# A change to a kernel

A Trainium2 kernel in Tile. Each change is traced through the code before it is run; then its result is given, and at the end why.

## The inputs

From the reference program:

~~~python
kernel_name = 'mk_macaron_d1_jaxref_r4_e87e2b'
~~~

The reference program's inputs, by name, type and shape:

~~~text
L0_attn_x: float32 [16, 512, 256]
L0_attn_Wq: float32 [256, 1024]
L0_attn_bq: float32 [1024]
L0_attn_Wkv: float32 [256, 2048]
L0_attn_bkv: float32 [2048]
L0_attn_Wo: float32 [1024, 256]
L0_attn_bo: float32 [256]
L0_ffn_slot_query: float32 [1, 16, 256]
L0_ffn_d_Wq: float32 [256, 256]
L0_ffn_d_Wk: float32 [256, 256]
L0_ffn_d_Wv: float32 [256, 256]
L0_ffn_d_Wo: float32 [256, 256]
L0_ffn_d_bq: float32 [256]
L0_ffn_d_bk: float32 [256]
L0_ffn_d_bv: float32 [256]
L0_ffn_d_bo: float32 [256]
L0_ffn_c_Wq: float32 [256, 256]
L0_ffn_c_Wk: float32 [256, 256]
L0_ffn_c_Wv: float32 [256, 256]
L0_ffn_c_Wo: float32 [256, 256]
L0_ffn_c_bq: float32 [256]
L0_ffn_c_bk: float32 [256]
L0_ffn_c_bv: float32 [256]
L0_ffn_c_bo: float32 [256]
L0_ffn_e_ln_g: float32 [16, 256]
L0_ffn_e_ln_b: float32 [16, 256]
L0_ffn_e_W1: float32 [16, 256, 1024]
L0_ffn_e_b1: float32 [16, 1024]
L0_ffn_e_Wg: float32 [16, 256, 1024]
L0_ffn_e_bg: float32 [16, 1024]
L0_ffn_e_W2: float32 [16, 1024, 256]
L0_ffn_e_b2: float32 [16, 256]
~~~

## The kernel

This version passes the check below.

~~~python
import math
from contextlib import ExitStack
import concourse.bass as bass
import concourse.tile as tile
from concourse import mybir
from concourse.masks import make_identity
from concourse._compat import with_exitstack
F32 = mybir.dt.float32
AF = mybir.ActivationFunctionType
ALU = mybir.AluOpType
AX = mybir.AxisListType
PSUM = bass.MemoryType.PSUM
P = 128
NB, S, D = 16, 512, 256
NT = S // P
NC = D // P
GB = 4
PB = 2
FH, DH = 16, 16
NS = 16
F = 1024
NF = F // P
NQ = 4
QW = F // NQ
NL = QW // P
R = P // NQ
EW = NC * F
EARLY, BUFS = 7, 11
AH, DQ = 16, 64
HG = 4
NHG = AH // HG
EPS = 1e-5
NEG = -1.0e30
BIG = 3.0e38
R_CBQ, R_CBK, R_CBV, R_B2, R_BQ, R_BK, R_BV, R_ALL = 0, 2, 4, 6, 38, 46, 54, 62
@with_exitstack
def macaron_kernel(ctx: ExitStack, tc: tile.TileContext, a: dict, out: bass.AP):
    nc = tc.nc
    ctx.enter_context(tc.manual_schedule(engines={mybir.EngineType.PE}))
    const = ctx.enter_context(tc.tile_pool(name="const", bufs=1))
    resident = ctx.enter_context(tc.tile_pool(name="resident", bufs=1))
    small = ctx.enter_context(tc.tile_pool(name="small", bufs=4))
    psum = ctx.enter_context(tc.tile_pool(name="psum", bufs=8, space=PSUM))
    def ps(name):
        return psum.tile([P, 512], F32, tag="b", name=name, bufs=8)
    def place(b, name):
        return resident.tile([P, NT * D], F32, tag=f"r{b}", name=f"{name}{b}")
    def by_token(t):
        return t.rearrange("p (t d) -> p t d", t=NT)
    def by_width(t):
        return t.rearrange("p (c s) -> p c s", c=NC)
    xin = a["attn_x"].rearrange("b (t p) d -> b p t d", p=P)
    xout = out.rearrange("b (t p) d -> b p t d", p=P)
    xs = [by_token(place(b, "x")) for b in range(NB)]
    def chunks(t, src, eng):
        eng.dma_start(t, src.rearrange("(c p) f -> p c f", p=P))
        return t
    ident = const.tile([P, P], F32, tag="ident", name="ident")
    make_identity(nc, ident)
    eps = const.tile([P, 1], F32, tag="eps", name="eps")
    nc.gpsimd.memset(eps, EPS)
    own = const.tile([P, P // DH], F32, tag="own", name="own")
    nc.gpsimd.memset(own, 1.0)
    nc.gpsimd.affine_select(out=own, in_=own, compare_op=ALU.is_ge, fill=0.0, base=0,
                            pattern=[[-DH, P // DH]], channel_multiplier=1)
    nc.gpsimd.affine_select(out=own, in_=own, compare_op=ALU.is_ge, fill=0.0, base=DH - 1,
                            pattern=[[DH, P // DH]], channel_multiplier=-1)
    dcol = const.tile([P, 3 * NC], F32, tag="dcol", name="dcol")
    qk = const.tile([P, NC, FH * NS], F32, tag="qk", name="qk")
    sbias = const.tile([P, NC], F32, tag="sbias", name="sbias")
    bcol = const.tile([P, R_ALL], F32, tag="bcol", name="bcol")
    b1g = const.tile([P, 2, NS, NF], F32, tag="b1g", name="b1g")
    with tc.tile_pool(name="setup", bufs=1) as su:
        for t in range(NT):
            nc.sync.dma_start(xs[0][:, t, :], xin[0][:, t, :])
        sq = su.tile([NS, D], F32, tag="sq", name="sq")
        nc.scalar.dma_start(sq, a["slot_query"][0])
        d_wq = chunks(su.tile([P, NC, D], F32, tag="d_wq", name="d_wq"), a["d_Wq"], nc.sync)
        d_wk = chunks(su.tile([P, NC, D], F32, tag="d_wk", name="d_wk"), a["d_Wk"], nc.sync)
        drow = su.tile([3 * NC, P], F32, tag="drow", name="drow")
        for r, nm in enumerate(("d_bq", "d_bk", "d_bv")):
            nc.scalar.dma_start(drow[r * NC:(r + 1) * NC, :], a[nm].rearrange("(c p) -> c p", p=P))
        for b in range(1, NB):
            nc.sync.dma_start(xs[b], xin[b])
        pt = ps("p_sqT")
        for c in range(NC):
            nc.tensor.transpose(pt[:, c * NS:(c + 1) * NS], sq[:, c * P:(c + 1) * P], ident[:NS, :NS])
        nc.tensor.transpose(pt[:, 2 * NS:2 * NS + 3 * NC], drow, ident[:3 * NC, :3 * NC])
        sqT = su.tile([P, NC, NS], F32, tag="sqT", name="sqT")
        nc.vector.tensor_copy(sqT.rearrange("p c q -> p (c q)"), pt[:, :NC * NS])
        nc.vector.tensor_copy(dcol, pt[:, 2 * NS:2 * NS + 3 * NC])
        d_wkT = su.tile([P, NC, D], F32, tag="d_wkT", name="d_wkT")
        pw = ps("p_wkT")
        for c in range(NC):
            for k in range(NC):
                nc.tensor.transpose(pw[:, c * D + k * P:c * D + (k + 1) * P], d_wk[:, k, c * P:(c + 1) * P], ident)
        nc.scalar.copy(d_wkT.rearrange("p c d -> p (c d)"), pw)
        qT = su.tile([P, NC, NS], F32, tag="qT", name="qT")
        qbd = su.tile([P, NC, P], F32, tag="qbd", name="qbd")
        pq = ps("p_q")
        for c in range(NC):
            for k in range(NC):
                nc.tensor.matmul(pq[:, c * NS:(c + 1) * NS], d_wq[:, k, c * P:(c + 1) * P], sqT[:, k, :],
                                 start=(k == 0), stop=(k == NC - 1))
            nc.vector.tensor_scalar(qT[:, c, :], pq[:, c * NS:(c + 1) * NS], dcol[:, c:c + 1],
                                    1.0 / math.sqrt(DH), ALU.add, ALU.mult)
            nc.vector.tensor_tensor(
                qbd[:, c, :].rearrange("p (h q) -> p h q", q=NS),
                qT[:, c, :].unsqueeze(1).to_broadcast([P, P // DH, NS]),
                own.unsqueeze(2).to_broadcast([P, P // DH, NS]), ALU.mult)
        pk = ps("p_qk")
        for k in range(NC):
            for c in range(NC):
                nc.tensor.matmul(pk[:, k * FH * NS + c * P:k * FH * NS + (c + 1) * P],
                                 d_wkT[:, c, k * P:(k + 1) * P], qbd[:, c, :], start=True, stop=True)
        nc.vector.tensor_copy(qk.rearrange("p k q -> p (k q)"), pk)
        pb = ps("p_sb")
        for c in range(NC):
            nc.tensor.matmul(pb[:, c:c + 1], qbd[:, c, :], dcol[:, NC + c:NC + c + 1], start=True, stop=True)
        nc.vector.tensor_copy(sbias, pb[:, :NC])
    causal = const.tile([P, S], F32, tag="causal", name="causal")
    nc.gpsimd.memset(causal, 0.0)
    nc.gpsimd.affine_select(out=causal, in_=causal, compare_op=ALU.is_ge, fill=NEG, base=S - P,
                            pattern=[[-1, S]], channel_multiplier=1)
    def more_constants(su):
        brow = su.tile([R_ALL, P], F32, tag="brow", name="brow", bufs=1)
        for r, nm in ((R_CBQ, "c_bq"), (R_CBK, "c_bk"), (R_CBV, "c_bv")):
            nc.sync.dma_start(brow[r:r + NC, :], a[nm].rearrange("(c p) -> c p", p=P))
        nc.sync.dma_start(brow[R_B2:R_B2 + NS * NC, :], a["e_b2"].rearrange("e (c p) -> (e c) p", p=P))
        for r, src in ((R_BQ, a["attn_bq"]), (R_BK, a["attn_bkv"][0:AH * DQ])):
            for u in range(2):
                nc.sync.dma_start(
                    brow[r + u * NHG:r + (u + 1) * NHG, :].rearrange("g (j i) -> g j i", j=HG),
                    src.rearrange("(g j u i) -> g u j i", g=NHG, j=HG, u=2)[:, u])
        nc.sync.dma_start(brow[R_BV:R_ALL, :], a["attn_bkv"][AH * DQ:].rearrange("(c p) -> c p", p=P))
        brs = []
        for k, nm in enumerate(("e_b1", "e_bg")):
            br = su.tile([NS * NQ, QW], F32, tag=f"br{k}", name=f"br{k}", bufs=1)
            nc.sync.dma_start(br, a[nm].rearrange("e (q i) -> (e q) i", q=NQ))
            brs.append(br)
        def pieces():
            pt = ps("p_bcol")
            nc.tensor.transpose(pt[:, :R_ALL], brow, ident[:R_ALL, :R_ALL])
            nc.vector.tensor_copy(bcol, pt[:, :R_ALL])
            pt = ps("p_b1g")
            n = NS * NQ
            for k, br in enumerate(brs):
                for l in range(NL):
                    i = k * NL + l
                    nc.tensor.transpose(pt[:, i * n:(i + 1) * n], br.rearrange("r (p l) -> r l p", l=NL)[:, l],
                                        ident[:n, :n])
                    nc.vector.tensor_copy(b1g[:, k].rearrange("p e (l q) -> p l e q", l=NL)[:, l],
                                          pt[:, i * n:(i + 1) * n].rearrange("p (e q) -> p e q", q=NQ))
        return pieces
    mvs, rstds = {}, {}
    def token_stats(b, t):
        g = b // PB
        if b % PB == 0 and t == 0:
            mvs[g] = small.tile([P, PB * NT, 2], F32, tag=f"mv{g}", name=f"mv{g}", bufs=2)
        st = small.tile([P, 6], F32, tag="bnst", name=f"bnst{b}_{t}")
        nc.vector.bn_stats(st, xs[b][:, t, :])
        nc.vector.bn_aggr(mvs[g][:, (b % PB) * NT + t, :], st)
    def inverse_std(dst, var, n, name):
        std = small.tile([P, n], F32, tag=f"std{n}", name=f"std_{name}")
        nc.scalar.activation(std, var, AF.Sqrt, bias=eps)
        nc.vector.reciprocal(dst, std)
    def pair_stats(g):
        for b in range(g * PB, (g + 1) * PB):
            for t in range(NT):
                token_stats(b, t)
    def pair_rstd(g, parts=1):
        rstds[g] = small.tile([P, PB * NT], F32, tag=f"rstd{g}", name=f"rstd{g}", bufs=1)
        n = PB * NT // parts
        for i in range(parts):
            inverse_std(rstds[g][:, i * n:(i + 1) * n], mvs[g][:, i * n:(i + 1) * n, 1], n, f"g{g}_{i}")
    def normalized(pool, b, bufs):
        h = pool.tile([P, NT, D], F32, tag="h", name=f"h{b}", bufs=bufs)
        for t in range(NT):
            i = (b % PB) * NT + t
            nc.vector.tensor_scalar(h[:, t, :], xs[b][:, t, :], mvs[b // PB][:, i, 0:1],
                                    rstds[b // PB][:, i:i + 1], ALU.subtract, ALU.mult)
        return h
    def width_first(h, b, hT, c):
        pt = ps(f"p_hT{b}_{c}")
        for t in range(NT):
            nc.tensor.transpose(pt[:, t * P:(t + 1) * P], h[:, t, c * P:(c + 1) * P], ident)
        if c == 0:
            nc.scalar.copy(hT[:, c, :], pt)
        else:
            nc.vector.tensor_copy(hT[:, c, :], pt)
    def ffn(n, last, ahead=None, then=None):
        with ExitStack() as es:
            fs = es.enter_context(tc.tile_pool(name=f"ffn{n}", bufs=1))
            kT = fs.tile([P, NC, NB, NS], F32, tag="kT", name="kT")
            vT = fs.tile([P, NC, NB, NS], F32, tag="vT", name="vT")
            c_wo = fs.tile([P, NC, D], F32, tag="c_wo", name="c_wo")
            cbo = fs.tile([P, D], F32, tag="cbo", name="cbo")
            hTs = {}
            with tc.tile_pool(name=f"early{n}", bufs=1) as ew, tc.tile_pool(name=f"slots{n}", bufs=1) as ss:
                w = {nm: ss.tile([P, NC, D], F32, tag=nm, name=nm) for nm in ("c_Wk", "c_Wv", "c_Wq", "d_Wo")}
                d_wv = ss.tile([P, NC, D], F32, tag="d_wv", name="d_wv")
                wvm = ss.tile([P, 2, NC, D], F32, tag="wvm", name="wvm")
                nc.scalar.dma_start(d_wv, a["d_Wv"].rearrange("(c p) f -> p c f", p=P))
                nc.gpsimd.memset(wvm, 0.0)
                for par in range(2):
                    for c in range(NC):
                        nc.gpsimd.tensor_copy(
                            wvm[:, par, c].rearrange("p (g two d) -> p g two d", two=2, d=DH)[:, :, par],
                            d_wv[:, c].rearrange("p (g two d) -> p g two d", two=2, d=DH)[:, :, par])
                rows = {}
                for nm, src in (("sqbo", a["slot_query"][0].unsqueeze(0).to_broadcast([P // NS, NS, D])),
                                ("dbo", a["d_bo"].partition_broadcast(P)),
                                ("ln_g", a["e_ln_g"].unsqueeze(0).to_broadcast([P // NS, NS, D])),
                                ("ln_b", a["e_ln_b"].unsqueeze(0).to_broadcast([P // NS, NS, D]))):
                    rows[nm] = ss.tile([P, D], F32, tag=nm, name=nm)
                    nc.sync.dma_start(rows[nm], src)
                for nm in w:
                    nc.sync.dma_start(w[nm], a[nm].rearrange("(c p) f -> p c f", p=P))
                nc.sync.dma_start(c_wo, a["c_Wo"].rearrange("(c p) f -> p c f", p=P))
                nc.sync.dma_start(cbo, a["c_bo"].partition_broadcast(P))
                nc.vector.tensor_scalar_mul(cbo, cbo, 0.5 / FH)
                nc.vector.tensor_tensor(rows["sqbo"], rows["sqbo"], rows["dbo"], ALU.add)
                load = Experts(ew)
                slots_and_experts(n, ss, load, w, wvm, rows, hTs, kT, vT)
            if ahead is not None:
                ahead()
            with tc.tile_pool(name=f"comb{n}", bufs=2) as cp:
                combine(n, cp, hTs, kT, vT, c_wo, cbo, last)
                if then is not None:
                    then()
    class Experts:
        def __init__(self, early):
            self.early, self.late, self.tiles, self.n = early, None, {}, 0
        def more(self, count=1):
            for _ in range(count):
                i, self.n = self.n, self.n + 1
                if i >= 3 * NS:
                    return
                e, k = divmod(i, 3)
                at = i if i < EARLY else i % BUFS
                pool = self.early if at < EARLY else self.late
                t = pool.tile([P, EW], F32, tag=f"w{at}", name=f"w{e}_{k}")
                src = a[("e_W1", "e_Wg", "e_W2")[k]][e]
                if k < 2:
                    nc.sync.dma_start(t, src.rearrange("(p c) f -> p (c f)", c=NC))
                    self.tiles[i] = t.rearrange("p (c f) -> p c f", c=NC)
                else:
                    nc.sync.dma_start(t.rearrange("p (q r) -> p q r", q=NQ),
                                      src.rearrange("(q p l) d -> p q (l d)", q=NQ, l=NL))
                    self.tiles[i] = t.rearrange("p (q l d) -> p q l d", q=NQ, l=NL)
        def of(self, e, k):
            while self.n <= 3 * e + k:
                self.more()
            return self.tiles[3 * e + k]
    def slots_and_experts(n, ss, load, w, wvm, rows, hTs, kT, vT):
        moT = ss.tile([P, NC, NB * NS], F32, tag="moT", name="moT")
        o = ss.tile([P, 2, D], F32, tag="o", name="o")
        oT = ss.tile([P, NC, NS, NB], F32, tag="oT", name="oT")
        hET = ss.tile([P, NC, NS + 1, NB], F32, tag="hET", name="hET")
        nc.gpsimd.memset(hET[:, :, NS, :], 0.0)
        def half_of_slots(m):
            po = ps(f"p_o{m}")
            for c in range(NC):
                nc.tensor.matmul(po[:, :D], moT[:, c, m * P:(m + 1) * P], w["d_Wo"][:, c, :],
                                 start=(c == 0), stop=(c == NC - 1))
            om = o[:, m, :]
            nc.vector.tensor_tensor(om, po[:, :D], rows["sqbo"], ALU.add)
            st = small.tile([P, 6], F32, tag="bnst", name=f"bnstE{m}")
            mv = small.tile([P, 2], F32, tag="mvE", name=f"mvE{m}")
            rs = small.tile([P, 1], F32, tag="rsE", name=f"rsE{m}")
            nc.vector.bn_stats(st, om)
            nc.vector.bn_aggr(mv, st)
            inverse_std(rs, mv[:, 1:2], 1, f"e{m}")
            hE = ss.tile([P, D], F32, tag="hE", name=f"hE{m}")
            nc.vector.tensor_scalar(hE, om, mv[:, 0:1], rs, ALU.subtract, ALU.mult)
            nc.vector.tensor_tensor(hE, hE, rows["ln_g"], ALU.mult)
            nc.vector.tensor_tensor(hE, hE, rows["ln_b"], ALU.add)
            def turned():
                pt = ps(f"p_oT{m}")
                for c in range(NC):
                    nc.tensor.transpose(pt[:, c * P:(c + 1) * P], om[:, c * P:(c + 1) * P], ident)
                for c in range(NC):
                    nc.tensor.transpose(pt[:, (NC + c) * P:(NC + c + 1) * P],
                                        hE.rearrange("p (i c) -> p c i", c=NC)[:, c], ident)
                nb = P // NS
                for c in range(NC):
                    nc.vector.tensor_copy(
                        hET[:, c, :NS, m * nb:(m + 1) * nb].rearrange("p e b -> p b e"),
                        pt[:, (NC + c) * P:(NC + c + 1) * P].rearrange("p (b e) -> p b e", e=NS))
                for c in range(NC):
                    b2 = bcol[:, R_B2:R_B2 + NS * NC].rearrange("p (e c) -> p c e", c=NC)[:, c]
                    nc.vector.tensor_tensor(
                        oT[:, c, :, m * nb:(m + 1) * nb].rearrange("p e b -> p b e"),
                        pt[:, c * P:(c + 1) * P].rearrange("p (b e) -> p b e", e=NS),
                        b2.unsqueeze(1).to_broadcast([P, nb, NS]), ALU.add)
            return turned
        def queries(b):
            pqs = []
            for c in range(NC):
                pq = ps(f"p_cq{b}_{c}")
                for k in range(NC):
                    nc.tensor.matmul(pq, w["c_Wq"][:, k, c * P:(c + 1) * P], hTs[b][:, k, :],
                                     start=(k == 0), stop=(k == NC - 1))
                pqs.append(pq)
            qT = by_width(place(b, f"cq{n}_"))
            for c in range(NC):
                bias = bcol[:, R_CBQ + c:R_CBQ + c + 1]
                if c == 0:
                    nc.scalar.activation(qT[:, c, :], pqs[c], AF.Identity, bias=bias)
                else:
                    nc.vector.tensor_scalar(qT[:, c, :], pqs[c], bias, 1.0, ALU.add, ALU.mult)
            hTs[b] = qT
        with tc.tile_pool(name=f"disp{n}", bufs=2) as dp:
            hs, ats, zT = {}, {}, None
            constants = more_constants(dp) if n == 0 else None
            tail = None
            load.more(EARLY)
            def norm(b):
                if b >= NB:
                    return
                if b % PB == 0:
                    pair_rstd(b // PB, PB if n == 0 and b == 0 else 1)
                hs[b] = normalized(dp, b, 4)
                if n == 0 and b % PB == 0 and b + PB < NB:
                    pair_stats(b // PB + 1)
            if n == 0:
                pair_stats(0)
            norm(0)
            norm(1)
            for i in range(NB + 2):
                if i < NB:
                    hTs[i] = by_width(place(i, f"hT{n}_"))
                    for c in range(NC):
                        width_first(hs[i], i, hTs[i], c)
                if i > 2:
                    atT = weights_transposed(dp, i - 2, ats.pop(i - 2))
                if 0 <= i - 1 < NB:
                    ats[i - 1] = slot_weights(dp, i - 1, hTs[i - 1])
                if i == 2:
                    atT = weights_transposed(dp, 0, ats.pop(0))
                if i == 5 and n == 0:
                    constants()
                if i > 0:
                    norm(i + 1)
                if i >= 2:
                    b = i - 2
                    if b % GB == 0:
                        if b > 0:
                            gathered(b // GB - 1, zT, moT, wvm)
                        zT = dp.tile([P, NC, FH, GB, NS], F32, tag="zT", name=f"zT{b}", bufs=1)
                    slot_sums(b, zT, hs.pop(b), atT)
                    if b == NB // 2:
                        tail = half_of_slots(0)
                    if b == NB // 2 + 1:
                        tail()
            queries(0)
            gathered(NB // GB - 1, zT, moT, wvm)
            queries(1)
            tail = half_of_slots(1)
        with tc.tile_pool(name=f"late{n}", bufs=1) as lw, tc.tile_pool(name=f"exp{n}", bufs=2) as ep:
            load.late = lw
            load.more(BUFS - EARLY)
            queries(2)
            queries(3)
            tail()
            experts(ep, load, w, hET, oT, kT, vT, [lambda b=b: queries(b) for b in range(4, NB)])
    def slot_weights(dp, b, hT):
        at = dp.tile([P, NC, S], F32, tag="at", name=f"at{b}")
        rsum = small.tile([P, NC], F32, tag="rsum", name=f"rsum{b}")
        mx = small.tile([P, NC], F32, tag="nmx", name=f"nmx{b}")
        for c in range(NC):
            psc = ps(f"p_ds{b}_{c}")
            for k in range(NC):
                nc.tensor.matmul(psc, qk[:, k, c * P:(c + 1) * P], hT[:, k, :], start=(k == 0), stop=(k == NC - 1))
            nc.vector.tensor_reduce(mx[:, c:c + 1], psc, AX.X, ALU.max)
            nc.gpsimd.tensor_tensor(mx[:, c:c + 1], mx[:, c:c + 1], sbias[:, c:c + 1], ALU.add)
            nc.gpsimd.tensor_tensor(mx[:, c:c + 1], sbias[:, c:c + 1], mx[:, c:c + 1], ALU.subtract)
            nc.scalar.activation(at[:, c, :], psc, AF.Exp, bias=mx[:, c:c + 1], accum_out=rsum[:, c:c + 1])
        rinv = small.tile([P, NC], F32, tag="rinv", name=f"rinv{b}")
        nc.vector.reciprocal(rinv, rsum)
        for c in range(NC):
            nc.gpsimd.tensor_scalar(at[:, c, :], at[:, c, :], rinv[:, c:c + 1], 1.0, ALU.mult, ALU.mult)
        return at
    def weights_transposed(dp, b, at):
        atT = dp.tile([P, NT, FH * NS], F32, tag="atT", name=f"atT{b}", bufs=1)
        for t0 in range(0, NT, 2):
            pt = ps(f"p_atT{b}_{t0}")
            for t in range(2):
                for c in range(NC):
                    nc.tensor.transpose(pt[:, t * 256 + c * P:t * 256 + (c + 1) * P],
                                        at[:, c, (t0 + t) * P:(t0 + t + 1) * P], ident)
            dst = atT[:, t0:t0 + 2, :].rearrange("p t q -> p (t q)")
            if t0 == 0:
                nc.scalar.copy(dst, pt)
            else:
                nc.vector.tensor_copy(dst, pt)
        return atT
    def slot_sums(b, zT, h, atT):
        pz = ps(f"p_z{b}")
        for c in range(NC):
            for t in range(NT):
                nc.tensor.matmul(pz[:, c * 256:(c + 1) * 256], h[:, t, c * P:(c + 1) * P], atT[:, t, :],
                                 start=(t == 0), stop=(t == NT - 1))
        nc.vector.tensor_copy(zT[:, :, :, b % GB, :], pz.rearrange("p (c h q) -> p c h q", c=NC, h=FH))
    def gathered(g, zT, moT, wvm):
        w = GB * NS
        pm = ps(f"p_mo{g}")
        for m in range(NC):
            for par in range(2):
                for c in range(NC):
                    for q in range(NQ):
                        h = m * (FH // 2) + q * 2 + par
                        nc.tensor.matmul(pm[q * R:(q + 1) * R, m * w:(m + 1) * w],
                                         wvm[:, par, c, m * P + q * R:m * P + (q + 1) * R],
                                         zT[:, c, h].rearrange("p b q -> p (b q)"),
                                         start=(par == 0 and c == 0), stop=(par == 1 and c == NC - 1))
        for m in range(NC):
            nc.vector.tensor_scalar(moT[:, m, g * w:(g + 1) * w], pm[:, m * w:(m + 1) * w],
                                    dcol[:, 2 * NC + m:2 * NC + m + 1], 1.0, ALU.add, ALU.mult)
    def experts(ep, load, w, hET, oT, kT, vT, fillers):
        o2T = ep.tile([P, NC, NS, NB], F32, tag="o2T", name="o2T", bufs=1)
        ugs = []
        for i in range(2):
            ug = ep.tile([P, NL, NQ, R], F32, tag=f"ug{i}", name=f"ug{i}", bufs=1)
            nc.gpsimd.memset(ug, 0.0)
            ugs.append(ug)
        pus, raws, ys = {}, {}, {}
        def hidden(e, k):
            if k == 0:
                pus[e] = ps(f"p_u{e}")
            wk = load.of(e, k)
            for c in range(NC):
                for q in range(NQ):
                    nc.tensor.matmul(pus[e][q * R:(q + 1) * R, k * QW:(k + 1) * QW],
                                     hET[:, c, e:e + 2, :].rearrange("p e b -> p (e b)"),
                                     wk[:, c, q * QW:(q + 1) * QW], start=(c == 0), stop=(c == NC - 1))
            if k == 1:
                raws[e] = ep.tile([P, 2, P, NL], F32, tag="raw", name=f"raw{e}")
                nc.scalar.copy(raws[e].rearrange("p k i l -> p (k i l)"), pus.pop(e))
        def gate(e):
            raw = raws.pop(e)
            pt = ps(f"p_raw{e}")
            for k in range(2):
                for l in range(NL):
                    i = k * NL + l
                    nc.tensor.transpose(pt[:, i * P:(i + 1) * P], raw[:, k, :, l], ident)
            u = ep.tile([P, 2, NF, NB], F32, tag="u", name=f"u{e}")
            nc.vector.tensor_tensor(u, pt.rearrange("p (k f r) -> p k f r", k=2, f=NF)[:, :, :, :NB],
                                    b1g[:, :, e, :].unsqueeze(3).to_broadcast([P, 2, NF, NB]), ALU.add)
            nc.scalar.activation(u, u, AF.Silu)
            nc.vector.tensor_tensor(ugs[e % 2].rearrange("p l q r -> p (l q) r")[:, :, :NB], u[:, 0], u[:, 1],
                                    ALU.mult)
        def back(e):
            w2 = load.of(e, 2)
            py = ps(f"p_y{e}")
            for l in range(NL):
                for q in range(NQ):
                    nc.tensor.matmul(py[q * R:(q + 1) * R, :D], ugs[e % 2][:, l, q, :], w2[:, q, l, :],
                                     start=(l == 0), stop=(l == NL - 1))
            ys[e] = ep.tile([P, D], F32, tag="y", name=f"y{e}")
            nc.scalar.copy(ys[e], py[:, :D])
        def onto_slots(e):
            y = ys.pop(e)
            pf = ps(f"p_f{e}")
            for c in range(NC):
                nc.tensor.transpose(pf[:, c * P:(c + 1) * P], y[:, c * P:(c + 1) * P], ident)
            to = o2T[:, :, e, :]
            nc.vector.tensor_reduce(to, pf[:, :NC * P].rearrange("p (c q r) -> p c r q", c=NC, q=NQ)[:, :, :NB, :],
                                    AX.X, ALU.add)
            nc.vector.tensor_tensor(to, to, oT[:, :, e, :], ALU.add)
        def keys_values(e0, ne):
            for dst, wm, r, s in ((kT, w["c_Wk"], R_CBK, 1.0 / math.sqrt(DH)), (vT, w["c_Wv"], R_CBV, 1.0)):
                pk = ps(f"p_kv{r}_{e0}")
                for c in range(NC):
                    at = pk[:, c * ne * NB:(c + 1) * ne * NB]
                    for k in range(NC):
                        nc.tensor.matmul(at, wm[:, k, c * P:(c + 1) * P],
                                         o2T[:, k, e0:e0 + ne].rearrange("p e b -> p (e b)"),
                                         start=(k == 0), stop=(k == NC - 1))
                    nc.vector.tensor_scalar(dst[:, c, :, e0:e0 + ne].rearrange("p b e -> p e b"),
                                            at.rearrange("p (e b) -> p e b", b=NB),
                                            bcol[:, r + c:r + c + 1], s, ALU.add, ALU.mult)
        for e in range(NS + 3):
            if e < NS:
                hidden(e, 0)
                hidden(e, 1)
            if 0 <= e - 2 < NS:
                back(e - 2)
            if 0 <= e - 1 < NS:
                gate(e - 1)
            if 0 <= e - 3 < NS:
                onto_slots(e - 3)
            if (2 <= e < 11 or e >= NS) and fillers:
                fillers.pop(0)()
            if 0 <= e - 3 < NS and (e - 3) % 4 == 3:
                keys_values(e - 6, 4)
            load.more(3)
        for one in fillers:
            one()
    def combine(n, cp, qTs, kT, vT, c_wo, cbo, last):
        xl, vws, ats, atTs, src = {}, {}, {}, {}, xout if n else xin
        def of_slots(b):
            bds = []
            for nm, t in (("kbd", kT), ("vbd", vT)):
                bd = cp.tile([P, NC, P], F32, tag=nm, name=f"{nm}{b}")
                nc.gpsimd.tensor_tensor(
                    bd.rearrange("p c (h e) -> p c h e", e=NS),
                    t[:, :, b, :].unsqueeze(2).to_broadcast([P, NC, P // DH, NS]),
                    own.unsqueeze(1).unsqueeze(3).to_broadcast([P, NC, P // DH, NS]), ALU.mult)
                bds.append(bd)
            return bds
        def values(b, vbd):
            vws[b] = cp.tile([P, NC, D], F32, tag="vw", name=f"vw{b}", bufs=4)
            pc = ps(f"p_vw{b}")
            for c in range(NC):
                nc.tensor.matmul(pc[:, c * D:(c + 1) * D], vbd[:, c, :], c_wo[:, c, :], start=True, stop=True)
            nc.vector.scalar_tensor_tensor(vws[b], pc.rearrange("p (c d) -> p c d", c=NC), 0.5,
                                           cbo.unsqueeze(1).to_broadcast([P, NC, D]), ALU.mult, ALU.add)
        def weigh(j, kbd):
            b, t0 = divmod(j, NT // 2)
            psc = ps(f"p_cs{j}")
            for t in range(2):
                tok = slice((2 * t0 + t) * P, (2 * t0 + t + 1) * P)
                for c in range(NC):
                    nc.tensor.matmul(psc[:, t * 256 + c * P:t * 256 + (c + 1) * P], qTs[b][:, c, tok], kbd[:, c, :],
                                     start=True, stop=True)
            sc = psc.rearrange("p (g e) -> p g e", e=NS)
            ng = 2 * FH
            mx = small.tile([P, ng], F32, tag="mx", name=f"mx{j}")
            nc.vector.tensor_reduce(mx, sc, AX.X, ALU.max)
            at = cp.tile([P, ng, NS], F32, tag="cat", name=f"cat{j}", bufs=5)
            nc.vector.tensor_tensor(at, sc, mx.unsqueeze(2).to_broadcast([P, ng, NS]), ALU.subtract)
            nc.scalar.activation(at, at, AF.Exp)
            sm = small.tile([P, ng], F32, tag="sm", name=f"sm{j}")
            nc.vector.tensor_reduce(sm, at, AX.X, ALU.add)
            nc.vector.reciprocal(sm, sm)
            nc.gpsimd.tensor_tensor(at, at, sm.unsqueeze(2).to_broadcast([P, ng, NS]), ALU.mult)
            ats[j] = at.rearrange("p g e -> p (g e)")
        def turned(j):
            at = ats.pop(j)
            atTs[j] = cp.tile([P, NC, 2 * P], F32, tag="catT", name=f"catT{j}")
            pt = ps(f"p_catT{j}")
            for c in range(NC):
                for t in range(2):
                    nc.tensor.transpose(pt[:, c * 256 + t * P:c * 256 + (t + 1) * P],
                                        at[:, t * 256 + c * P:t * 256 + (c + 1) * P], ident)
            nc.scalar.copy(atTs[j].rearrange("p c q -> p (c q)"), pt)
        def onto_tokens(j):
            b, t0 = divmod(j, NT // 2)
            atT = atTs.pop(j)
            py = ps(f"p_cy{j}")
            for t in range(2):
                for c in range(NC):
                    nc.tensor.matmul(py[:, t * D:(t + 1) * D], atT[:, c, t * P:(t + 1) * P], vws[b][:, c, :],
                                     start=(c == 0), stop=(c == NC - 1))
            if t0 == 0:
                xs[b] = by_token(place(b, f"x{n + 1}_"))
            xt = xs[b][:, 2 * t0:2 * t0 + 2, :]
            nc.vector.tensor_tensor(xt, py.rearrange("p (t d) -> p t d", t=2), xl[b][:, 2 * t0:2 * t0 + 2, :],
                                    ALU.add)
            if last:
                nc.sync.dma_start(xout[b][:, 2 * t0:2 * t0 + 2, :], xt)
        def fetch(b):
            if b < NB:
                xl[b] = cp.tile([P, NT, D], F32, tag="xl", name=f"xl{n}_{b}", bufs=4)
                nc.sync.dma_start(xl[b], src[b])
        nj = NB * NT // 2
        kbd, vbd = of_slots(0)
        for b in range(3):
            fetch(b)
        for j in range(nj + 4):
            b = j // 2
            if j < nj:
                weigh(j, kbd)
                if j % 2 == 0:
                    values(b, vbd)
                    if b + 1 < NB:
                        nxt = of_slots(b + 1)
                    fetch(b + 3)
                else:
                    kbd, vbd = nxt
            if 0 <= j - 3 < nj:
                turned(j - 3)
            if j >= 4:
                onto_tokens(j - 4)
    def attention_weights(aw):
        wq = aw.tile([P, NC, AH * DQ], F32, tag="wq", name="wq")
        wk = aw.tile([P, NC, AH * DQ], F32, tag="wk", name="wk")
        wv = aw.tile([P, NC, AH * DQ], F32, tag="wv", name="wv")
        wo = aw.tile([P, AH * DQ // P, D], F32, tag="wo", name="wo")
        cos = aw.tile([P, S], F32, tag="cos", name="cos")
        sin = aw.tile([P, S], F32, tag="sin", name="sin")
        for t, src in ((wq, a["attn_Wq"]), (wk, a["attn_Wkv"][:, 0:AH * DQ])):
            cols = src.rearrange("(c p) (g j u i) -> c g u p j i", p=P, g=NHG, j=HG, u=2)
            for hg in range(NHG):
                for c in range(NC):
                    for u in range(2):
                        at = (hg * 2 + u) * P
                        nc.sync.dma_start(t[:, c, at:at + P].rearrange("p (j i) -> p j i", j=HG),
                                          cols[c, hg, u])
        nc.sync.dma_start(wv, a["attn_Wkv"][:, AH * DQ:].rearrange("(c p) f -> p c f", p=P))
        nc.sync.dma_start(cos, a["cos"])
        nc.sync.dma_start(sin, a["sin"])
        nc.sync.dma_start(wo, a["attn_Wo"].rearrange("(c p) d -> p c d", p=P))
        row = aw.tile([P, D], F32, tag="row", name="row")
        nc.sync.dma_start(row, a["attn_bo"].partition_broadcast(P))
        return wq, wk, wv, wo, cos, sin, row
    def attention(wq, wk, wv, wo, cos, sin, row):
        with tc.tile_pool(name="att", bufs=2) as ap:
            hTs, hs = {}, {}
            def enter(b):
                if b % PB == 0 and b > 0:
                    pair_rstd(b // PB)
                if b % PB == PB - 1 and b + 1 < NB:
                    pair_stats((b + 1) // PB)
                hs[b] = normalized(ap, b, 1)
                for t in range(NT):
                    nc.gpsimd.tensor_tensor(xs[b][:, t, :], xs[b][:, t, :], row, ALU.add)
            def width(b):
                if b >= NB:
                    return []
                enter(b)
                hTs[b] = ap.tile([P, NC, S], F32, tag="hT", name=f"ahT{b}")
                return [lambda c=c: width_first(hs[b], b, hTs[b], c) for c in range(NC)]
            def rotated(b, hg, nm, w, r):
                prods = {}
                def half(u):
                    pq = ps(f"p_{nm}{b}_{hg}_{u}")
                    for k in range(NC):
                        nc.tensor.matmul(pq, w[:, k, (hg * 2 + u) * P:(hg * 2 + u + 1) * P], hTs[b][:, k, :],
                                         start=(k == 0), stop=(k == NC - 1))
                    bias = bcol[:, r + u * NHG + hg:r + u * NHG + hg + 1]
                    for i, tab in ((0, cos), (1, sin)) if u == 0 else ((2, sin), (3, cos)):
                        m = ap.tile([P, S], F32, tag=f"rope{i}", name=f"rope{nm}{b}_{hg}_{i}", bufs=2 - i // 2)
                        nc.vector.scalar_tensor_tensor(m, pq, bias, tab, ALU.add, ALU.mult)
                        prods[i] = m
                dst = ap.tile([P, HG // 2, S], F32, tag=f"{nm}T", name=f"{nm}T{b}_{hg}")
                def second():
                    half(1)
                    nc.gpsimd.tensor_tensor(prods[0], prods[0], prods[2], ALU.subtract)
                    nc.gpsimd.tensor_tensor(prods[1], prods[1], prods[3], ALU.add)
                    for j in range(HG):
                        for u in range(2):
                            p0 = (j % 2) * DQ + u * (DQ // 2)
                            nc.sync.dma_start(dst[p0:p0 + DQ // 2, j // 2, :],
                                              prods[u][j * 32:(j + 1) * 32, :])
                return dst, [lambda: half(0), second]
            def values(b, hg):
                v = ap.tile([P, NT, HG * DQ], F32, tag="v", name=f"v{b}_{hg}")
                def two(t0):
                    pv = ps(f"p_v{b}_{hg}_{t0}")
                    for t in range(2):
                        for k in range(NC):
                            nc.tensor.matmul(pv[:, t * 256:(t + 1) * 256],
                                             hTs[b][:, k, (t0 + t) * P:(t0 + t + 1) * P],
                                             wv[:, k, hg * HG * DQ:(hg + 1) * HG * DQ],
                                             start=(k == 0), stop=(k == NC - 1))
                    nc.scalar.copy(v[:, t0:t0 + 2, :].rearrange("p t d -> p (t d)"), pv)
                return v, [lambda: two(0), lambda: two(2)]
            qoff = [P * i * (i + 1) // 2 for i in range(NT + 1)]
            koff = [0]
            for i in range(NT):
                koff.append(koff[-1] + S - i * P)
            def weigh(b, hg, pair, qT, kT):
                nm = f"{b}_{hg}_{pair}"
                pr = [ap.tile([P, qoff[NT]], F32, tag="pr", name=f"pr{nm}_{j}", bufs=3) for j in range(2)]
                mn = small.tile([P, NT, 2], F32, tag="amn", name=f"amn{nm}")
                rs = small.tile([P, NT, 2], F32, tag="ars", name=f"ars{nm}")
                place, banks = {}, {}
                for i in reversed(range(NT)):
                    w = (i + 1) * P
                    for j in range(2):
                        if i > 0:
                            banks[i, j] = ps(f"p_as{nm}_{i}_{j}")
                        psc = banks[max(i, 1), j]
                        at = psc[:, 2 * P:3 * P] if i == 0 else psc[:, :w]
                        pp = slice(j * DQ, (j + 1) * DQ)
                        nc.tensor.matmul(at, qT[pp, pair, i * P:(i + 1) * P], kT[pp, pair, :w],
                                         start=True, stop=True)
                        place[i, j] = at
                for i in reversed(range(NT)):
                    w = (i + 1) * P
                    for j in range(2):
                        blk = pr[j][:, qoff[i]:qoff[i + 1]]
                        nc.vector.tensor_tensor_reduce(
                            out=blk, in0=place[i, j], in1=causal[:, S - w:], scale=-1.0 / math.sqrt(DQ),
                            scalar=BIG, op0=ALU.add, op1=ALU.min, accum_out=mn[:, i, j:j + 1])
                        nc.scalar.activation(blk, blk, AF.Exp, bias=mn[:, i, j:j + 1], scale=-1.0,
                                             accum_out=rs[:, i, j:j + 1])
                for i in reversed(range(NT)):
                    nc.vector.reciprocal(rs[:, i, :], rs[:, i, :])
                    for j in range(2):
                        blk = pr[j][:, qoff[i]:qoff[i + 1]]
                        nc.gpsimd.tensor_scalar(blk, blk, rs[:, i, j:j + 1], 1.0, ALU.mult, ALU.mult)
                return pr
            def turned(nm, pr):
                prT = [ap.tile([P, koff[NT]], F32, tag="prT", name=f"prT{nm}_{j}") for j in range(2)]
                def columns(j, ts):
                    pt = ps(f"p_prT{nm}_{j}_{ts[0]}")
                    at = 0
                    for t in ts:
                        for i in range(t, NT):
                            nc.tensor.transpose(pt[:, at:at + P], pr[j][:, qoff[i] + t * P:qoff[i] + (t + 1) * P],
                                                ident)
                            at += P
                    nc.scalar.copy(prT[j][:, koff[ts[0]]:koff[ts[0]] + at], pt[:, :at])
                return prT, [lambda j=j, ts=ts: columns(j, ts)
                             for ts in ((2, 3), (1,), (0,)) for j in range(2)]
            def sum_values(nm, hg, pair, prT, v, oT):
                po = ps(f"p_av{nm}")
                for t in range(NT):
                    for j in range(2):
                        hd = (pair * 2 + j) * DQ
                        nc.tensor.matmul(po[j * DQ:(j + 1) * DQ, t * P:], v[:, t, hd:hd + DQ],
                                         prT[j][:, koff[t]:koff[t + 1]], start=(t == 0), stop=(t == NT - 1))
                bias = bcol[:, R_BV + hg * (HG // 2) + pair:R_BV + hg * (HG // 2) + pair + 1]
                nc.vector.tensor_scalar(oT[:, pair, :], po, bias, 1.0, ALU.add, ALU.mult)
            def leave(b, hg, oT):
                def two(t0):
                    py = ps(f"p_ay{b}_{hg}_{t0}")
                    for t in range(2):
                        for pair in range(HG // 2):
                            nc.tensor.matmul(py[:, t * D:(t + 1) * D],
                                             oT[:, pair, (t0 + t) * P:(t0 + t + 1) * P],
                                             wo[:, hg * (HG // 2) + pair, :],
                                             start=(pair == 0), stop=(pair == HG // 2 - 1))
                    xt = xs[b][:, t0:t0 + 2, :]
                    nc.vector.tensor_tensor(xt, py.rearrange("p (t d) -> p t d", t=2), xt, ALU.add)
                    if hg == NHG - 1:
                        for t in range(2):
                            token_stats(b, t0 + t)
                        nc.sync.dma_start(xout[b][:, t0:t0 + 2, :], xt)
                return [lambda: two(0), lambda: two(2)]
            units = [(b, hg) for b in range(NB) for hg in range(NHG)]
            q, k, v, oT, prT, pr = {}, {}, {}, {}, {}, {}
            def pair_name(p):
                return "_".join(map(str, (*units[p // 2], p % 2)))
            def queries_keys(u):
                if u >= len(units):
                    return []
                b, hg = units[u]
                q[u], one = rotated(b, hg, "q", wq, R_BQ)
                k[u], two = rotated(b, hg, "k", wk, R_BK)
                return one + two
            def some_values(u):
                if u >= len(units):
                    return []
                v[u], pieces = values(*units[u])
                return pieces
            def scores(p):
                if p // 2 < len(units):
                    pr[p] = weigh(*units[p // 2], p % 2, q[p // 2], k[p // 2])
            def turn(p, work):
                pieces = []
                if p // 2 < len(units):
                    prT[p], pieces = turned(pair_name(p), pr.pop(p))
                order = work[:3] + pieces[:3] + work[3:4] + pieces[3:] + work[4:]
                for one in order:
                    one()
            for one in width(0) + queries_keys(0) + some_values(0) + queries_keys(1):
                one()
            scores(0)
            turn(0, [])
            for p in range(2 * len(units)):
                u, pair = divmod(p, 2)
                scores(p + 1)
                if pair == 0:
                    oT[u] = ap.tile([P, HG // 2, S], F32, tag="oT", name=f"aoT{u}")
                sum_values(pair_name(p), units[u][1], pair, prT.pop(p), v[u], oT[u])
                if pair == 0:
                    out_of = leave(*units[u - 1], oT.pop(u - 1)) if u else []
                    late = width(units[u + 2][0]) if u + 2 < len(units) and units[u + 2][1] == 0 else []
                    turn(p + 1, out_of + some_values(u + 1) + late)
                else:
                    turn(p + 1, queries_keys(u + 2))
            for one in leave(*units[-1], oT.pop(len(units) - 1)):
                one()
    with ExitStack() as es:
        held = []
        def ahead():
            held.extend(attention_weights(es.enter_context(tc.tile_pool(name="attw", bufs=1, side="right"))))
        def first_stats():
            pair_stats(0)
            pair_rstd(0)
        ffn(0, False, ahead, first_stats)
        attention(*held)
    ffn(1, True)
_INS = [
    "L0_attn_x", "L0_attn_Wq", "L0_attn_bq", "L0_attn_Wkv", "L0_attn_bkv", "L0_attn_Wo", "L0_attn_bo",
    "L0_ffn_slot_query", "L0_ffn_d_Wq", "L0_ffn_d_Wk", "L0_ffn_d_Wv", "L0_ffn_d_Wo", "L0_ffn_d_bq",
    "L0_ffn_d_bk", "L0_ffn_d_bv", "L0_ffn_d_bo", "L0_ffn_c_Wq", "L0_ffn_c_Wk", "L0_ffn_c_Wv", "L0_ffn_c_Wo",
    "L0_ffn_c_bq", "L0_ffn_c_bk", "L0_ffn_c_bv", "L0_ffn_c_bo", "L0_ffn_e_ln_g", "L0_ffn_e_ln_b",
    "L0_ffn_e_W1", "L0_ffn_e_b1", "L0_ffn_e_Wg", "L0_ffn_e_bg", "L0_ffn_e_W2", "L0_ffn_e_b2",
]
def _rotary_tables():
    import numpy as np
    inv = np.float32(1.0) / np.power(np.float32(10000.0), np.arange(0, DQ, 2, dtype=np.float32) / np.float32(DQ))
    ang = inv.astype(np.float32)[:, None] * np.arange(S, dtype=np.float32)[None, :]
    return {"cos": np.tile(np.cos(ang), (HG, 1)), "sin": np.tile(np.sin(ang), (HG, 1))}
def kernel(**inputs):
    import numpy as _np
    import concourse.bacc as _bacc
    import concourse.tile as _tile
    from concourse import mybir as _mybir
    from concourse.bass_utils import run_bass_kernel_spmd as _run
    nc = _bacc.Bacc("TRN2", target_bir_lowering=False, num_devices=1)
    arrays, args = {}, {}
    given = {n.removeprefix("L0_").removeprefix("ffn_"): inputs[n] for n in _INS} | _rotary_tables()
    for name, v in given.items():
        v = _np.ascontiguousarray(v)
        arrays[f"in_{name}_dram"] = v
        args[name] = nc.dram_tensor(f"in_{name}_dram", v.shape, _mybir.dt.from_np(v.dtype), kind="ExternalInput").ap()
    out = nc.dram_tensor("out_0_dram", (NB, S, D), F32, kind="ExternalOutput").ap()
    with _tile.TileContext(nc) as tc:
        macaron_kernel(tc, args, out)
    r = _run(nc, [arrays], core_ids=[0])
    return r.results[0]["out_0_dram"]
~~~

## The check

Each version is built for the chip and then run in the instruction-level simulator with its race detector on. The run must end, and the outputs must be finite and agree with the reference within bounds. A version can fail by a data race, a semaphore race, a deadlock, NaN or inf, wrong values, a read of memory that it has not written, or a refusal by the build. The simulator fills memory that was never written with NaN and refuses most reads of bytes that still belong to an earlier tile. Tile gives a tile its slot at its first write; tiles of one tag take their slots in the order in which the code first writes them, while other ready work may be reordered; a deadlock over slots is found when the kernel is built.

## Change 1, to the kernel above

~~~diff
--- before.py
+++ after.py
@@ -65,6 +65,8 @@
                             pattern=[[-DH, P // DH]], channel_multiplier=1)
     nc.gpsimd.affine_select(out=own, in_=own, compare_op=ALU.is_ge, fill=0.0, base=DH - 1,
                             pattern=[[DH, P // DH]], channel_multiplier=-1)
+    own2 = const.tile([P, 2], F32, tag="own2", name="own2")
+    nc.vector.tensor_reduce(own2, own.rearrange("p (q two) -> p two q", two=2), AX.X, ALU.add)
     dcol = const.tile([P, 3 * NC], F32, tag="dcol", name="dcol")
     qk = const.tile([P, NC, FH * NS], F32, tag="qk", name="qk")
     sbias = const.tile([P, NC], F32, tag="sbias", name="sbias")
@@ -501,12 +503,13 @@
         xl, vws, ats, atTs, src = {}, {}, {}, {}, xout if n else xin
         def of_slots(b):
             bds = []
-            for nm, t in (("kbd", kT), ("vbd", vT)):
-                bd = cp.tile([P, NC, P], F32, tag=nm, name=f"{nm}{b}")
+            for nm, t, mask in (("kbd", kT, own2), ("vbd", vT, own)):
+                n = mask.shape[1]
+                bd = cp.tile([P, NC, n * NS], F32, tag=nm, name=f"{nm}{b}")
                 nc.gpsimd.tensor_tensor(
                     bd.rearrange("p c (h e) -> p c h e", e=NS),
-                    t[:, :, b, :].unsqueeze(2).to_broadcast([P, NC, P // DH, NS]),
-                    own.unsqueeze(1).unsqueeze(3).to_broadcast([P, NC, P // DH, NS]), ALU.mult)
+                    t[:, :, b, :].unsqueeze(2).to_broadcast([P, NC, n, NS]),
+                    mask.unsqueeze(1).unsqueeze(3).to_broadcast([P, NC, n, NS]), ALU.mult)
                 bds.append(bd)
             return bds
         def values(b, vbd):
@@ -522,13 +525,16 @@
             for t in range(2):
                 tok = slice((2 * t0 + t) * P, (2 * t0 + t + 1) * P)
                 for c in range(NC):
-                    nc.tensor.matmul(psc[:, t * 256 + c * P:t * 256 + (c + 1) * P], qTs[b][:, c, tok], kbd[:, c, :],
-                                     start=True, stop=True)
+                    for q in range(NQ):
+                        rows = slice(q * R, (q + 1) * R)
+                        at = t * 256 + c * P + q * R
+                        nc.tensor.matmul(psc[:, at:at + R], qTs[b][rows, c, tok], kbd[rows, c, :],
+                                         start=True, stop=True)
             sc = psc.rearrange("p (g e) -> p g e", e=NS)
             ng = 2 * FH
             mx = small.tile([P, ng], F32, tag="mx", name=f"mx{j}")
             nc.vector.tensor_reduce(mx, sc, AX.X, ALU.max)
-            at = cp.tile([P, ng, NS], F32, tag="cat", name=f"cat{j}", bufs=5)
+            at = cp.tile([P, ng, NS], F32, tag="cat", name=f"cat{j}", bufs=7)
             nc.vector.tensor_tensor(at, sc, mx.unsqueeze(2).to_broadcast([P, ng, NS]), ALU.subtract)
             nc.scalar.activation(at, at, AF.Exp)
             sm = small.tile([P, ng], F32, tag="sm", name=f"sm{j}")
@@ -568,21 +574,21 @@
         kbd, vbd = of_slots(0)
         for b in range(3):
             fetch(b)
-        for j in range(nj + 4):
-            b = j // 2
-            if j < nj:
-                weigh(j, kbd)
-                if j % 2 == 0:
-                    values(b, vbd)
-                    if b + 1 < NB:
-                        nxt = of_slots(b + 1)
-                    fetch(b + 3)
-                else:
-                    kbd, vbd = nxt
-            if 0 <= j - 3 < nj:
-                turned(j - 3)
-            if j >= 4:
-                onto_tokens(j - 4)
+        for b in range(NB + 2):
+            if b < NB:
+                weigh(2 * b, kbd)
+                weigh(2 * b + 1, kbd)
+            if b >= 2:
+                turned(2 * b - 4)
+            if b < NB:
+                values(b, vbd)
+                if b + 1 < NB:
+                    kbd, vbd = of_slots(b + 1)
+                fetch(b + 3)
+            if b >= 2:
+                turned(2 * b - 3)
+                onto_tokens(2 * b - 4)
+                onto_tokens(2 * b - 3)
     def attention_weights(aw):
         wq = aw.tile([P, NC, AH * DQ], F32, tag="wq", name="wq")
         wk = aw.tile([P, NC, AH * DQ], F32, tag="wk", name="wk")
~~~

### Trace

1. The diff, hunk by hunk.
- Hunk 1: new const tile `own2` [128, 2] fp32, written by a VectorE `tensor_reduce` over a view of `own`.
- Hunk 2: `of_slots` builds `kbd` from `own2`, shape [P, NC, 32] instead of [P, NC, 128]; `vbd` keeps `own` and [P, NC, 128]. New local name `n`.
- Hunk 3: `weigh` splits each score matmul into `NQ` = 4 matmuls over partition slices `rows` of 32, all writing `psc` (tag "b"). Tag "cat" goes from 5 to 7 buffers.
- Hunk 4: the loop of `combine` runs per batch `b`, reordering `weigh`, `turned`, `values`, `of_slots`, `fetch`, `onto_tokens`; tags "cat", "catT", "vw", "xl", "kbd", "vbd", "mx", "sm", "b", "r{b}".

2. `own2`. The two `affine_select` calls leave `own[p, h]` = 1 where p − 16h ≥ 0 and 15 + 16h − p ≥ 0, so h = p // 16. The view `"p (q two) -> p two q"` puts h = 2q + two, and the reduce over q gives `own2[p, two]` = 1 where (p // 16) % 2 == two. p = 5: h = 0, (1, 0). p = 50: h = 3, (0, 1). p = 127: h = 7, (0, 1). The reduce is traced after both selects and long before `of_slots`, as a tracked tile access; fp32, SBUF to SBUF, start partition 0. All of `own2` is written before its first read.

3. `of_slots`. Does `n = mask.shape[1]` clobber the `n` of `combine`? The assignment is inside the nested function without `nonlocal`, so it is local; `fetch` and `onto_tokens` keep the outer `n`. `kbd` viewed as `p c h e` is [128, 2, 2, 16], and both broadcasts are [P, NC, 2, NS]. The GpSimd operands are SBUF only and the whole tile is written. `vbd` has n = 8, n·NS = 128, the old shape.

4. Values of the split matmul. Old column `c*P + h*16 + e` held the sum over the 16 partitions of head h of q·k. New: for quadrant q, rows 32q..32q+31 hold heads 2q and 2q+1; `kbd[rows, c, two*16 + e]` is nonzero only on head 2q + two. The output column is `t*256 + c*128 + q*32 + two*16 + e`, which equals h*16 + e within the block. First: t=0, c=0, q=0 writes columns 0..31. Middle: t=1, c=0, q=2 writes 320..351, heads 4 and 5. Last: t=1, c=1, q=3 writes 480..511. Sixteen matmuls cover 0..511 once. Each has `start=True, stop=True`; later starts clear bits and not data, and nothing accumulates. Run one at a time, the arithmetic equals the old.

5. Operand legality. The stationary operand `qTs[b][rows, c, tok]` is [32, 128], the moving operand `kbd[rows, c, :]` is [32, 32]; both start at partition 0, 32, 64 or 96, and the output starts at partition 0. The Trainium skill, "TensorE: Matmul & The Clock Gate", states that the row tile position follows the start partition of the operands, at 0/32/64/96, and that matmuls on different row groups run concurrently, starting about 4 ns apart. So the four `q` matmuls are legal, and are four different row tiles.

6. Where do those row tiles write? `psc = ps(f"p_cs{j}")` is [128, 512] fp32: 2048 bytes per partition, exactly one bank. For j = 0, t = 0, c = 0:
- q=0, row tile 0: bytes 0..127, partitions 0..127
- q=1, row tile 32: bytes 128..255, partitions 0..127
- q=2, row tile 64: bytes 256..383
- q=3, row tile 96: bytes 384..511

All four share one bank and all four quadrants, 32 fp32 columns each, issued back to back.

7. Does anything separate them? The Trainium skill, "PSUM — Partial Sum Buffer", states that different row tiles must not access the same bank at the same time, that software has to synchronise them, that a different address in the bank and quadrant still collides, and that such writes raised the collision error at four or more fp32 columns. Here there are 32. The loop holds only the `matmul` call, with no wait, drain or dependency; the columns are disjoint, so no data dependency links q=0 to q=1. Tile gives two TensorE instructions queue order only. Queue order fixes start and end order, and does not keep q=1 from starting while q=0 still writes. `manual_schedule` for PE keeps them adjacent as written.

8. Contrast with the existing tiled matmuls. Attention's `weigh` uses row slices `pp` at 0 and 64, but writes `banks[max(i, 1), j]`, a separate tile per `j`. `gathered`, `hidden` and `back` slice the output partitions, which are column tiles with full 128-row operands. The new loop is the only place that puts different row tiles into one bank, and the conflict stands from `weigh(0, kbd)` in `ffn(0)` onward.

9. Slot counts in the new loop.
- "cat", 7 slots: b=0 makes cat0, 1; b=1 cat2, 3; b=2 cat4, 5, then `turned(0)` and `turned(1)` free 0 and 1. Peak is 6 live; b=3 makes 6, 7 beside 2..5, again 6.
- "catT", 2 slots: `turned(2b-4)`, `turned(2b-3)`, then both `onto_tokens`; the next trip's reuse waits on earlier PE work.
- "vw", 4 slots: vw b is last read at trip b+2; at trip 4, vw 2, 3, 4 are live.
- "kbd"/"vbd", 2 slots: `of_slots(b + 1)` follows both `weigh` calls and `values(b, vbd)`, so the rebinding comes after the last use.
- "xl", 4 slots: xl0..2 up front, xl3 at trip 0, xl4 at trip 1 needs xl0, released by `onto_tokens(1)` at trip 2. The DMA waits for that slot. Does trip 2 need anything behind it? For n = 1 the release is the VectorE add, and the stores read `xt`, not `xl`; the adds need xl0 only. A store delays only the release of `place(b)`, which is not reused. xl5 needs xl1, freed at trip 3, likewise independent. No cycle.
- "b": each PSUM tile is read out within the function that makes it.

10. Indices at the end. b=15: `weigh(30)`, `weigh(31)`; b=16: `turned(28)`, `turned(29)`; b=17: 30 and 31, both stored. `place(b, ...)` overwrites `qTs[b]` two trips after its last `weigh`.

11. Space. "cat" adds 2 × 2048 bytes; "kbd" drops 2 × 768; `own2` adds 8 before padding. Net about 2.5 KiB per partition. During `comb0`: resident 64 KiB, attw about 37, const and small about 10, ffn 7, comb about 45: near 165 of about 208 KiB.

12. Weighing. Mask, indices, slots and space close. One fault remains: four row tiles write one PSUM bank back to back with queue order only (steps 6 and 7), on every schedule, at the first `weigh` of `combine`. A build-time check could refuse the same pattern, but no printed line shows one. The expected first failure is a PSUM bank conflict reported as a data race.

Verdict before the run: it fails with a data race (chance of passing: 14 in 100).

### Result

The version failed with a data race.

~~~text
PsumBankConflict: PSUM bank conflict (core 0): PE WRITE(p_cs0_2748) and the earlier PE WRITE(p_cs0_2748) both use PSUM bank 5, partitions 0-31, and nothing orders them: the earlier instruction is PE instruction #1187 and engine PE is only synchronized with PE instructions through #1184. PSUM collision: two Tensor Engine matmuls from different row tiles (stationary operands at SBUF partitions 0 and 32, tiling mode 32x128) write the same PSUM bank quadrant (partitions 0-127 and 0-127) without ordering. The PE array runs different row tiles of one tiling mode concurrently; on trn2 this is NRT error 1004 (PSUM_COLLISION) at 4 or more fp32 columns per matmul and silently wrong sums at 1-2 columns.
Prior Instruction I-2749 :  PE Matmult wait:S[Pool_49]>=113 out=[dt.float32@p_cs0_2748_set:[[512, 128], [1, 32]]] in=[dt.float32@kbd0_2738_set:[[64, 32], [1, 32]], dt.float32@cq0_0_1632_set:[[1024, 32], [1, 128]]] start_tensor_calc=True stop_tensor_calc=True tile_size=(32, 128) tile_position=(0, 0) 
Current Instruction I-2750 :  PE Matmult out=[dt.float32@p_cs0_2748_set+32:[[512, 128], [1, 32]]] in=[dt.float32@kbd0_2738_set+2048:[[64, 32], [1, 32]], dt.float32@cq0_0_1632_set+32768:[[1024, 32], [1, 128]]] start_tensor_calc=True stop_tensor_calc=True tile_size=(32, 128) tile_position=(32, 0) 
~~~

## Trying a fix

Steps 6 and 7 found this fault. The message's #1187 and its successor are q=0 and q=1 of `weigh(0, kbd)`, row tiles 0 and 32, both writing `p_cs0` in bank 5. Each row tile needs its own PSUM tile.

~~~diff
--- before.py
+++ after.py
@@ -522,5 +522,5 @@
         def weigh(j, kbd):
             b, t0 = divmod(j, NT // 2)
-            psc = ps(f"p_cs{j}")
+            pcs = [ps(f"p_cs{j}_{q}") for q in range(NQ)]
             for t in range(2):
                 tok = slice((2 * t0 + t) * P, (2 * t0 + t + 1) * P)
@@ -528,13 +528,18 @@
                     for q in range(NQ):
                         rows = slice(q * R, (q + 1) * R)
-                        at = t * 256 + c * P + q * R
-                        nc.tensor.matmul(psc[:, at:at + R], qTs[b][rows, c, tok], kbd[rows, c, :],
+                        at = (t * NC + c) * R
+                        nc.tensor.matmul(pcs[q][:, at:at + R], qTs[b][rows, c, tok], kbd[rows, c, :],
                                          start=True, stop=True)
-            sc = psc.rearrange("p (g e) -> p g e", e=NS)
+            sc = [pc[:, :2 * NC * R].rearrange("p (a w e) -> p a w e", w=2, e=NS) for pc in pcs]
             ng = 2 * FH
             mx = small.tile([P, ng], F32, tag="mx", name=f"mx{j}")
-            nc.vector.tensor_reduce(mx, sc, AX.X, ALU.max)
+            mxq = mx.rearrange("p (a q w) -> p q a w", q=NQ, w=2)
+            for q in range(NQ):
+                nc.vector.tensor_reduce(mxq[:, q], sc[q], AX.X, ALU.max)
             at = cp.tile([P, ng, NS], F32, tag="cat", name=f"cat{j}", bufs=7)
-            nc.vector.tensor_tensor(at, sc, mx.unsqueeze(2).to_broadcast([P, ng, NS]), ALU.subtract)
+            atq = at.rearrange("p (a q w) e -> p q a w e", q=NQ, w=2)
+            for q in range(NQ):
+                nc.vector.tensor_tensor(atq[:, q], sc[q],
+                                        mxq[:, q].unsqueeze(3).to_broadcast([P, 2 * NC, 2, NS]), ALU.subtract)
             nc.scalar.activation(at, at, AF.Exp)
             sm = small.tile([P, ng], F32, tag="sm", name=f"sm{j}")
~~~

Row tile q alone writes `pcs[q]`, so no bank sees two row tiles while open. Columns (t, c, two, e) fill 0..127, and the views restore group t·16 + c·8 + 2q + two. Two `weigh` calls fill all 8 PSUM slots, but their readers need only cat slots freed by earlier PE work, so no slot cycle appears. SBUF is unchanged. The split four-dimensional views and a fault hidden in the new loop order are the remaining risks. Chance of passing: 86 in 100.

The patched version passed the check.

The run confirms that four banks, one per row tile, clear the conflict, and that the regrouped views give right values; the patched version was not run on a chip. It cures the fault, adds no order between the four row tiles, and keeps the 32-row split and the new loop. It gives up PSUM room: 128 of 512 columns used per score tile, and eight score tiles per trip in place of two, so later PSUM tiles wait for their slots to be read out. The forecast's "need only cat slots" is false: the reduces also take `mx` slots, freed by VectorE's subtractions.

## Why change 1 failed

The rule is in the Trainium skill, "PSUM — Partial Sum Buffer": different row tiles must not access one bank at the same time, and software must keep them apart. Before the change each score matmul used all 128 rows, so `psc` saw one row tile. A chip would be harmed: that page measured error 1004 at four or more fp32 columns per matmul. This kernel on a chip: not run.

The trace in hindsight. The forecast was right. Steps 6 and 7 decided it, and step 8 placed it. Step 7's "`manual_schedule` for PE keeps them adjacent" rested on builder behaviour that is not printed; the consecutive names I-2749 and I-2750 fit it for the first pair, though the message prints a PE position only for the earlier one. The doubt in step 12 is settled: the build did not refuse the pattern, and it accepted the slot counts of step 9 and the space of step 11. The failing version did not run its values to the end; the patched version keeps the products of step 4 in other PSUM columns and passed. The trace named no second fault, and the run of the patched version showed none.

To carry over. When a change splits a matmul over partition slices of its operands, list each slice's start partition beside the PSUM bank it writes. Different row tiles of one tiling mode that write the same PSUM quadrant need different banks or synchronisation, even with disjoint columns.
